# A change to a kernel

A Trainium2 kernel in Tile for eight cores. Each change is traced through the code before it is run; then its result is given, and at the end why.

## The inputs

From the reference program:

~~~python
kernel_name = 'mk_adaln_d1_jaxref_r4_60af2d'
~~~

The reference program's inputs, by name, type and shape, before any split over the cores:

~~~text
L0_attn_x: bfloat16 [4, 2048, 256]
L0_attn_Wq: bfloat16 [256, 256]
L0_attn_Wk: bfloat16 [256, 256]
L0_attn_Wv: bfloat16 [256, 256]
L0_attn_Wo: bfloat16 [256, 256]
L0_attn_bo: bfloat16 [256]
L0_attn_proj: bfloat16 [16, 64, 16]
L0_ffn_router_prob: bfloat16 [4, 512, 4]
L0_ffn_norm_w: bfloat16 [256]
L0_ffn_norm_b: bfloat16 [256]
L0_ffn_q_w: bfloat16 [256, 256]
L0_ffn_q_b: bfloat16 [256]
L0_ffn_k_w: bfloat16 [256, 256]
L0_ffn_k_b: bfloat16 [256]
L0_ffn_v_w: bfloat16 [256, 256]
L0_ffn_v_b: bfloat16 [256]
L0_ffn_o_w: bfloat16 [256, 256]
L0_ffn_o_b: bfloat16 [256]
L0_c: bfloat16 [4, 256]
L0_wmod: bfloat16 [256, 1536]
~~~

## The kernel

This version passes the check below. Parts that the changes do not touch are left out, as marked.

~~~python
import numpy as np
import ml_dtypes
import concourse.bass as bass
from concourse import mybir
from concourse.libnrt import (
    TRN2_NUM_CORES_PER_NODE,
    PhysicalAddress,
    get_dma_mask_from_physical,
    logical_to_physical_core_id,
)
BF = mybir.dt.bfloat16
F32 = mybir.dt.float32
ALU = mybir.AluOpType
ACTF = mybir.ActivationFunctionType
AX = mybir.AxisListType
ET = mybir.EngineType
GAMMA = 0.7
DEN_MAX = 1.0e36
RDEN_MAX = 1.4e32
EPS_F = 1e-6
EPS_LN = 1e-5
QBLOCKS = [(0, 512), (512, 256), (768, 128), (896, 128)]
def input_shard_spec():
    return {
        "L0_attn_x": (("core_a", "core_b"), "hbm", None),
        "L0_c": (("core_a", "core_b"), None),
    }
def _const_bf16():
    ident = np.eye(128, dtype=np.float32)
# ... lines 30 to 42 left out
def _const_f32():
# ... lines 44 to 58 left out
    return out
def _phys(rank_logical, node_id_4):
    return logical_to_physical_core_id(rank_logical, node_id_4, trn_type="TRN2")
def _engines(src, dst, count):
    free = get_dma_mask_from_physical(src, dst)
    mine = [e for e in range(16) if free >> e & 1][:count]
    return sum(1 << e for e in mine), len(mine)
def kernel(tc, ins, outs):
    nc = tc.nc
    out = outs[0]
    node = TRN2_NUM_CORES_PER_NODE
    cb_t = nc.inline_tensor(_const_bf16(), name="cst_b")
    cf_t = nc.inline_tensor(_const_f32(), name="cst_f")
    IN = {k.replace("L0_", ""): v for k, v in ins.items()}
    NB = len(QBLOCKS)
# ... lines 74 to 77 left out
    ):
        KVloc = sb.tile([128, 8, 33], F32, name="KVloc")
        KVrem = sb.tile([128, 8, 33], F32, name="KVrem")
        KL = [sb.tile([128, 4, 512], BF, name=f"KL{g}") for g in range(2)]
        KR = [sb.tile([128, 4, 512], BF, name=f"KR{g}") for g in range(2)]
        VL = [sb.tile([128, 4, 8, 64], BF, name=f"VL{g}") for g in range(2)]
        VR = [sb.tile([128, 4, 8, 64], BF, name=f"VR{g}") for g in range(2)]
        OUTS = [sb.tile([128, n // 128, 256], BF, name=f"OUT{j}") for j, (_, n) in enumerate(QBLOCKS)]
        OREC = [nc.dram_tensor(f"orec{j}", [8, n // 128, 128, 256], BF) for j, (_, n) in enumerate(QBLOCKS)]
# ... lines 87 to 91 left out
        with coll as cc:
            s_kv, s_g0, s_g1 = cc.sems[:3]
            s_out = cc.sems[3:]
            def big(name="big"):
                return ps.tile([128, 1024], F32, tag="big", name=name)
            def mm(name="mm"):
                return ps.tile([128, 512], F32, tag="mm", name=name)
            def mmb(name="mmb"):
                return ps.tile([128, 512], BF, tag="mm", name=name)
            def acc(name="acc"):
                return ps.tile([128, 512], F32, tag="acc", name=name)
            ones_b = sb.tile([128, 128], BF, name="ones_b")
            nc.vector.memset(ones_b[:], 1.0)
            def keep_warm(n, src=None, dst=None):
                if dst is None:
                    dst = acc("warm")[:]
                for _ in range(n):
                    nc.tensor.matmul(dst, ones_b[:], WU if src is None else src, start=True, stop=True)
            nc.scalar.preload_act_table_set("natural_log_exp_and_others")
            X = sb.tile([128, 8, 256], BF, name="X")
            xv = IN["attn_x"][0].rearrange("(t p) d -> p t d", p=128)
            CBI = sb.tile([128, 128], BF, name="CBI")
            CB = sb.tile([128, 1066], BF, name="CB")
            CF = sb.tile([128, 527], F32, name="CF")
            WN = {}
            def load_w(eng, key):
                t = sb.tile([128, 2, 256], BF, name="wn_" + key)
                eng.dma_start(out=t[:], in_=IN[key].rearrange("(c p) d -> p c d", p=128))
                WN[key] = t
            nc.sync.dma_start(out=X[:, 0:4, :], in_=xv[:, 0:4, :])
            WM = sb.tile([128, 2, 1536], BF, name="WM")
            wmv = IN["wmod"].rearrange("(k p) n -> p k n", p=128)
            nc.gpsimd.dma_start(out=WM[:, :, 0:512], in_=wmv[:, :, 0:512])
            cT = sb.tile([128, 2], BF, name="cT")
# ... lines 126 to 129 left out
            PJ = sb.tile([128, 8, 16], BF, name="PJ")
# ... lines 131 to 141 left out
            BO = sb.tile([128, 256], BF, name="BO")
            OB = sb.tile([128, 256], BF, name="OB")
            nc.sync.dma_start(out=BO[:], in_=IN["attn_bo"][:].unsqueeze(0).to_broadcast([128, 256]))
            NWC = sb.tile([128, 2], BF, name="NWC")
            NBC = sb.tile([128, 2], BF, name="NBC")
# ... lines 147 to 151 left out
            QBb = sb.tile([128, 4], BF, name="QBb")
            VBb = sb.tile([128, 4], BF, name="VBb")
# ... lines 154 to 156 left out
            for a in range(2):
                for du in range(2):
                    nc.sync.dma_start(out=QBb[a * 64 + du * 32:a * 64 + du * 32 + 32, :], in_=qbv[a])
                nc.sync.dma_start(out=VBb[a * 64:a * 64 + 32, :], in_=vbv[a])
            ident = CBI[:]
            IND = CB[:, 0:1024]
            IND8 = CB[:, 1024:1032]
# ... lines 164 to 166 left out
            PJN = sb.tile([128, 2, 4, 128], BF, name="PJN")
            nc.vector.memset(PJN[:], 0.0)
            epsT = sb.tile([128, 1], F32, name="epsT")
            nc.vector.memset(epsT[:], EPS_LN)
            ST = {}
            for nm in ("K", "Q"):
                ST[nm] = sb.tile([128, 1024], BF, name="ST" + nm)
            V1 = sb.tile([128, 8, 8, 33], BF, name="V1")
            nc.gpsimd.memset(V1[:, :, :, 32:33], 1.0)
            PJv = PJ[:].rearrange("p (c j) d -> p c j d", c=2)
            for j in range(4):
                for a in range(2):
                    nc.gpsimd.tensor_copy(
                        out=PJN[a * 64:a * 64 + 64, :, j, (2 * j + a) * 16:(2 * j + a) * 16 + 16],
                        in_=PJv[a * 64:a * 64 + 64, :, j, :],
                    )
            order = tc.manual_schedule(engines={ET.PE, ET.Activation, ET.DVE, ET.Pool})
            order.__enter__()
            e0 = sb.tile([128, 2], F32, name="e0")
            sil = sb.tile([128, 2], BF, name="sil")
            WT = {}
            def wtrans(key):
                tp = mmb("tr_w")
                for ic in range(2):
                    for oc in range(2):
                        nc.tensor.transpose(
                            tp[:, ic * 256 + oc * 128:ic * 256 + (oc + 1) * 128],
                            WN[key][:, oc, ic * 128:(ic + 1) * 128], ident,
                        )
                return tp
            def wcopy(key, tp, eng=None):
                t = sb.tile([128, 2, 256], BF, name="wt_" + key)
                if eng is None:
                    nc.scalar.copy(t[:].rearrange("p a b -> p (a b)"), tp[:])
                else:
                    eng.tensor_copy(out=t[:].rearrange("p a b -> p (a b)"), in_=tp[:])
                WT[key] = t
            def rstd(dst, var):
                nc.scalar.activation(dst, var, ACTF.Ln, bias=epsT[:])
                nc.scalar.activation(dst, dst, ACTF.Exp, scale=-0.5)
            st6 = sb.tile([128, 8, 6], F32, name="st6")
            mv = sb.tile([128, 8, 2], F32, name="mv")
            rs = sb.tile([128, 8], F32, name="rs")
            xh = sb.tile([128, 8, 256], BF, name="xh", tag="xh")
            hT = [sb.tile([128, 1024], BF, name=f"hT{c}") for c in range(2)]
            MC = sb.tile([128, 4], F32, name="MC")
            def stats(g):
                for t in range(4 * g, 4 * g + 4):
                    nc.vector.bn_stats(st6[:, t, :], X[:, t, :])
                for t in range(4 * g, 4 * g + 4):
                    nc.vector.bn_aggr(mv[:, t, :], st6[:, t, :])
            def xhat(g):
                for t in range(4 * g, 4 * g + 4):
                    nc.vector.tensor_scalar(
                        xh[:, t, :], X[:, t, :], mv[:, t, 0:1], rs[:, t:t + 1], ALU.subtract, ALU.mult
                    )
            def trans_h(g):
                tps = [mmb("tr_h") for c in range(2)]
                for i in range(4):
                    for c in range(2):
                        nc.tensor.transpose(
                            tps[c][:, i * 128:(i + 1) * 128], xh[:, 4 * g + i, c * 128:(c + 1) * 128], ident
                        )
                return tps
            def copy_h(g, c, tps):
                nc.scalar.activation(
                    hT[c][:, g * 512:(g + 1) * 512], tps[c][:], ACTF.Identity,
                    bias=MC[:, c:c + 1], scale=MC[:, 2 + c:3 + c],
                )
            PD = [sb.tile([128, 512], BF, name=f"PD{c}") for c in range(2)]
            MX = {n: sb.tile([128, 8, 16], F32, name="MX" + n) for n in "KQ"}
            NN = {n: sb.tile([128, 8, 16], F32, name="NN" + n) for n in "KQ"}
            FT = {n: [sb.tile([128, 1024], BF, name=f"FT{n}{c}") for c in range(2)] for n in "KQ"}
            SQA = sb.tile([128, 8, 1024], BF, name="SQA", tag="EQ")
            WU = SQA[:, 4, 0:512]
            nc.vector.memset(WU, 0.0)
            SQ = {"K": [SQA[:, 0, :], SQA[:, 1, :]], "Q": [SQA[:, 2, :], SQA[:, 3, :]]}
            def proj_mm(n, g):
                w = WT["attn_W" + n.lower()]
                pp = [acc("pT") for c in range(2)]
                for c in range(2):
                    for ic in range(2):
                        nc.tensor.matmul(
                            pp[c][:], w[:, ic, c * 128:(c + 1) * 128], hT[ic][:, g * 512:(g + 1) * 512],
                            start=(ic == 0), stop=(ic == 1),
                        )
                return pp
            def proj_copy(n, g, pp):
                sl = slice(g * 512, (g + 1) * 512)
                for c in range(2):
                    nc.scalar.activation(FT[n][c][:, sl], pp[c][:], ACTF.Copy, scale=0.25)
                    nc.gpsimd.tensor_tensor(SQ[n][c][:, sl], FT[n][c][:, sl], FT[n][c][:, sl], ALU.mult)
            def norms(n, g):
                nn = mm("nn")
                for i in range(4):
                    t = 4 * g + i
                    for c in range(2):
                        nc.tensor.matmul(
                            nn[:, i * 16:(i + 1) * 16].rearrange("p (u c h) -> p c u h", u=2, c=2)[:, c],
                            SQ[n][c][:, t * 128:(t + 1) * 128], IND8, start=True, stop=True,
                        )
                nc.scalar.copy(NN[n][:, 4 * g:4 * g + 4, :], nn[:, 0:64].rearrange("p (t h) -> p t h", h=16))
            HALF = (slice(0, 64), slice(64, 128))
            SWAP = (0, 1, 4, 5, 2, 3, 6, 7)
            def xw_tile(n, t, banks, stop):
                for c in range(2):
                    for u in range(2):
                        nc.tensor.matmul(
                            banks[u][:, c * 256:(c + 1) * 256], FT[n][c][HALF[u], t * 128:(t + 1) * 128],
                            PD[c][HALF[u], u * 256:(u + 1) * 256], start=True, stop=stop, skip_group_check=True,
                        )
            def pass1K(t):
                b = big("xw1")
                xw_tile("K", t, [b[:, 0:512], b[:, 512:1024]], True)
                nc.vector.tensor_reduce(
                    MX["K"][:, t, :], b[:].rearrange("p (h m) -> p h m", m=64), AX.X, ALU.max
                )
            def pass1Q(t):
                bs = [acc("xw1"), mm("xw1")]
                xw_tile("Q", t, bs, True)
                for u in range(2):
                    nc.vector.tensor_reduce(
                        MX["Q"][:, t, u * 8:(u + 1) * 8], bs[u][:].rearrange("p (h m) -> p h m", m=64), AX.X, ALU.max
                    )
            SHB = {}
            for n in "KQ":
                for g in range(2):
                    if n == "K":
                        SHB[n, g] = SQA[:, 5, g * 512:(g + 1) * 512].rearrange("p (i k) -> p i k", k=128)
                    else:
                        SHB[n, g] = sb.tile([128, 4, 128], BF, name=f"SHB{n}{g}")
                    if n == "K":
                        nc.gpsimd.memset(SHB[n, g][:], 0.0)
            def shift_a(n, g):
                sh = wk.tile([128, 4, 16], F32, name="sh")
                nc.gpsimd.tensor_tensor(
                    sh[:], MX[n][:, 4 * g:4 * g + 4, :], NN[n][:, 4 * g:4 * g + 4, :], ALU.add
                )
                sv = SHB[n, g][:]
                for r in (0, 64) if n == "K" else (0, 32, 64, 96):
                    nc.gpsimd.tensor_copy(out=sv[:, :, r:r + 16], in_=sh[:])
                for r in (0, 64) if n == "K" else (0, 32, 64, 96):
                    nc.gpsimd.tensor_tensor(sv[:, :, r + 16:r + 32], sh[:], sv[:, :, r:r + 16], ALU.subtract)
            def shift_b(n, g):
                tp = mmb("tr_s")
                for i in range(4):
                    nc.tensor.transpose(tp[:, i * 128:(i + 1) * 128], SHB[n, g][:, i, :], ident)
                nc.scalar.copy(ST[n][:, g * 512:(g + 1) * 512], tp[:])
            def vproj(t2):
                p = mm("vp")
                for u in range(2):
                    t = 2 * t2 + u
                    for ic in range(2):
                        nc.tensor.matmul(
                            p[:, u * 256:(u + 1) * 256], hT[ic][:, t * 128:(t + 1) * 128], WT["attn_Wv"][:, ic, :],
                            start=(ic == 0), stop=(ic == 1),
                        )
                nc.scalar.copy(
                    V1[:, 2 * t2:2 * t2 + 2, :, 0:32], p[:].rearrange("p (t r d) -> p t r d", t=2, d=32)
                )
            EK = {}
            def pass2K(t):
                b = big("xw2")
                banks = [b[:, 0:512], b[:, 512:1024]]
                xw_tile("K", t, banks, False)
                for u in range(2):
                    rows = HALF[u]
                    nc.tensor.matmul(
                        banks[u], ST["K"][rows, t * 128:(t + 1) * 128], IND[rows, u * 512:(u + 1) * 512],
                        start=False, stop=True, skip_group_check=True,
                    )
                EK[t] = wk.tile([128, 1024], BF, name="ek")
                nc.scalar.activation(EK[t][:], b[:], ACTF.Exp)
            def kvmm(t):
                for p in range(8):
                    b = SWAP[p]
                    nc.tensor.matmul(
                        kvacc[:, p * 33:p * 33 + 33], EK[t][:, b * 128:(b + 1) * 128], V1[:, t, p, :],
                        start=(t == 0 and p == 0), stop=(t == 7 and p == 7), skip_group_check=True,
                    )
            MR = sb.tile([128, 4, 256], F32, name="MR")
            SBr = MR[:, 1, :]
            CB1 = sb.tile([128, 256], F32, name="CB1")
            X1 = sb.tile([128, 8, 256], F32, name="X1")
            BHL = sb.tile([64, 256], BF, name="BHL")
            blo = wk.tile([128, 256], F32, name="sg", bufs=1)
            BOG = sb.tile([128, 256], F32, name="BOG")
            def modr(s):
                mr = mm("modr")
                for k in range(2):
                    nc.tensor.matmul(
                        mr[:], silb[:, k, :], WM[:, k, 512 + s * 512:1024 + s * 512],
                        start=(k == 0), stop=(k == 1),
                    )
                nc.scalar.copy(MR[:, 2 * s:2 * s + 2, :].rearrange("p a b -> p (a b)"), mr[:])
            def clamp(i, name, eng):
                dst = sb.tile([128, 256], F32, name=name)
                sg = wk.tile([128, 256], F32, name="sg", bufs=1)
                ab = wk.tile([128, 256], F32, name="ab", bufs=1)
                eng.tensor_scalar(sg[:], MR[:, i, :], 0.0, 2.0, ALU.is_ge, ALU.mult)
                eng.tensor_scalar(sg[:], sg[:], -1.0, None, ALU.add)
                eng.tensor_tensor(ab[:], sg[:], MR[:, i, :], ALU.mult)
                eng.tensor_scalar(ab[:], ab[:], 0.25, None, ALU.max)
                eng.tensor_tensor(dst[:], sg[:], ab[:], ALU.mult)
                return dst
            NWM = sb.tile([128, 4], F32, name="NWM")
            NBM = sb.tile([128, 4], F32, name="NBM")
            nwf = sb.tile([128, 2], F32, name="nwf")
            QB = sb.tile([128, 4], F32, name="QB")
            WD = {}
            def wdup(key):
                tp = wtrans(key)
                t = sb.tile([128, 2, 512], BF, name="wd_" + key)
                tv = t[:].rearrange("p c (a u d) -> p (c a) u d", u=2, d=32)
                src = tp[:].rearrange("p (a d) -> p a d", d=32)
                for u in range(2):
                    nc.vector.tensor_copy(out=tv[:, :, u, :], in_=src)
                WD[key] = t
            keep_warm(9)
            nc.scalar.activation(e0[:], cT[:], ACTF.Exp, scale=-1.0)
            stats(0)
            rstd(rs[:, 0:4], mv[:, 0:4, 1])
            nc.vector.tensor_scalar(e0[:], e0[:], 1.0, None, ALU.add)
            nc.vector.reciprocal(e0[:], e0[:])
            nc.vector.tensor_tensor(sil[:], cT[:], e0[:], ALU.mult)
            tpk = wtrans("attn_Wk")
            xhat(0)
            wcopy("attn_Wk", tpk)
            th = trans_h(0)
            mc = acc("modc")
            for i in range(4):
                for k in range(2):
# ... lines 399 to 402 left out
            nc.vector.tensor_copy(out=MC[:, 0:2], in_=mc[:, 0:2])
            nc.vector.tensor_scalar(MC[:, 2:4], mc[:, 2:4], 1.0, None, ALU.add)
            stats(1)
            copy_h(0, 0, th)
            tpp = ps.tile([128, 2048], BF, tag="big", name="tr_p")
# ... lines 408 to 420 left out
            th = trans_h(1)
            pass1K(0)
            copy_h(1, 0, th)
            copy_h(1, 1, th)
            pass1K(1)
            pp = proj_mm("K", 1)
            tpq = wtrans("attn_Wq")
            proj_copy("K", 1, pp)
            norms("K", 0)
            pass1K(2)
            wcopy("attn_Wq", tpq)
            silb = sb.tile([128, 2, 128], BF, name="silb")
            for k in range(2):
                nc.gpsimd.tensor_copy(out=silb[:, k, :], in_=sil[:, k:k + 1].to_broadcast([128, 128]))
            pass1K(3)
            shift_a("K", 0)
            pp = proj_mm("Q", 0)
            pass1K(4)
            proj_copy("Q", 0, pp)
            norms("K", 1)
            tpv = wtrans("attn_Wv")
            wcopy("attn_Wv", tpv)
            shift_b("K", 0)
            pass1K(5)
            pp = proj_mm("Q", 1)
            proj_copy("Q", 1, pp)
            pass1K(6)
            vproj(0)
            kvacc = acc("kvacc")
            pass2K(0)
            pass1K(7)
            shift_a("K", 1)
            norms("Q", 0)
            vproj(1)
            pass2K(1)
            kvmm(0)
            pass1Q(0)
            shift_b("K", 1)
            modr(0)
            pass2K(2)
            kvmm(1)
            pass1Q(1)
            modr(1)
            nc.gpsimd.tensor_scalar(CB1[:], MR[:, 2, :], 1.0, None, ALU.add)
            norms("Q", 1)
            pass2K(3)
# ... lines 467 to 476 left out
            pass1Q(4)
            shift_b("Q", 0)
            GA = clamp(0, "GA", nc.gpsimd)
            pass2K(6)
            kvmm(5)
            pass1Q(5)
            nc.vector.tensor_copy(out=nwf[:], in_=NWC[:])
            for s in range(2):
                nc.vector.tensor_tensor(NWM[:, 2 * s:2 * s + 2], NWC[:], CF[:, 2 * s:2 * s + 2], ALU.mult)
                nc.vector.tensor_tensor(NBM[:, 2 * s:2 * s + 2], NBC[:], CF[:, 2 * s:2 * s + 2], ALU.mult)
            nc.vector.tensor_copy(out=QB[:], in_=QBb[:])
            pass2K(7)
            kvmm(6)
            pass1Q(6)
            vs = mm("vs")
            for t in range(8):
                nc.tensor.matmul(
                    vs[:, 0:264], ones_b[:], V1[:, t, :, :].rearrange("p a b -> p (a b)"),
                    start=(t == 0), stop=(t == 7),
                )
            kvf = KVloc[:].rearrange("p a b -> p (a b)")
            nc.vector.tensor_scalar(kvf, vs[:, 0:264], EPS_F, None, ALU.mult)
            kvmm(7)
            nc.vector.tensor_tensor(kvf, kvf, kvacc[:, 0:264], ALU.add)
            pass1Q(7)
            shift_a("Q", 1)
            NE = 16
            def pair_send(transfers, sem):
                for arm in tc.SwitchCoreId([ET.Pool], n=4 * node):
                    lg = arm.logical
                    base = lg - lg % 8
                    me = arm.pa.phys
                    dst = _phys(base + ((lg % 8) ^ 1), arm.node_id_4)
                    mask, cnt = _engines(me, dst, NE)
                    assert cnt == NE, cnt
                    pa = PhysicalAddress.from_phys(dst)
                    for o, i in transfers:
                        cc.remote_dma(o, i, remote_sem=sem, pid=pa.pnc, routing_id=pa.rid, dma_engine_mask=mask)
            pair_send([(KVrem[:], KVloc[:])], s_kv)
            EQ = sb.tile([128, 8, 1024], BF, name="EQ", tag="EQ")
            def pass2Q(g, p2):
                sl = slice(g * 512, (g + 1) * 512)
                b = big("xwq")
                for i in range(2):
                    p = 2 * p2 + i
                    c, rows = p // 4, slice(32 * (p % 4), 32 * (p % 4) + 32)
                    nc.tensor.matmul(
                        b[:, i * 512:(i + 1) * 512], PD[c][rows, (p % 4) * 128:(p % 4 + 1) * 128],
                        FT["Q"][c][rows, sl], start=True, stop=False, skip_group_check=True,
                    )
                for i in range(2):
                    p = 2 * p2 + i
                    k, rows = SWAP[p], slice(32 * (p % 4), 32 * (p % 4) + 32)
                    nc.tensor.matmul(
                        b[:, i * 512:(i + 1) * 512], IND[rows, k * 128:(k + 1) * 128],
                        ST["Q"][rows, sl], start=False, stop=True, skip_group_check=True,
                    )
                nc.scalar.activation(
                    EQ[:, 2 * p2:2 * p2 + 2, sl], b[:].rearrange("p (a b) -> p a b", a=2), ACTF.Exp
                )
            pass2Q(0, 0)
            wdup("ffn_k_w")
            pass2Q(0, 1)
            nw2 = sb.tile([128, 2], F32, name="nw2")
            nc.vector.tensor_tensor(nw2[:], nwf[:], nwf[:], ALU.mult)
            KW2 = sb.tile([128, 2, 512], BF, name="KW2", tag="kw2")
            for ic in range(2):
                nc.vector.scalar_tensor_tensor(
                    KW2[:, ic, :], WD["ffn_k_w"][:, ic, :], nw2[:, ic:ic + 1], WD["ffn_k_w"][:, ic, :],
                    ALU.mult, ALU.mult,
                )
            nc.vector.memset(WD["ffn_k_w"][:].rearrange("p c (a u d) -> p (c a) u d", u=2, d=32)[:, :, 1, :], 0.0)
            shift_b("Q", 1)
            pass2Q(0, 2)
            sgp = mm("sig")
            for p in range(4):
                for ic in range(2):
                    nc.tensor.matmul(
                        sgp[:, p:p + 1], KW2[:, ic, p * 128:(p + 1) * 128], ones_b[:, 0:1],
                        start=(ic == 0), stop=(ic == 1),
                    )
# ... lines 558 to 563 left out
            SGK = sb.tile([128, 8], F32, name="SGK")
            nc.vector.tensor_copy(out=SGK[:], in_=sgp[:, 0:8])
            KBI = sb.tile([128, 4], F32, name="KBI")
            nc.vector.tensor_scalar(KBI[:], SGK[:, 0:4], 1e-30, None, ALU.add)
            pass2Q(0, 3)
            nc.scalar.activation(KBI[:], KBI[:], ACTF.Ln)
            nc.scalar.activation(KBI[:], KBI[:], ACTF.Exp, scale=0.5)
            nc.gpsimd.tensor_tensor(BOG[:], BO[:], GA[:], ALU.mult)
            nc.gpsimd.memset(BHL[:], 0.0)
            nc.gpsimd.tensor_copy(out=BHL[0:1, :], in_=BOG[0:1, :])
            nc.gpsimd.tensor_copy(out=blo[32:33, :], in_=BOG[32:33, :])
            nc.gpsimd.tensor_copy(out=BHL[32:33, :], in_=BOG[32:33, :])
            nc.gpsimd.tensor_tensor(BHL[32:33, :], blo[32:33, :], BHL[32:33, :], ALU.subtract)
            for g in range(2):
                nc.gpsimd.memset(VL[g][:, :, :, 32:64], 1.0)
            cc.wait_inc(s_kv, NE, acquire=[KVrem[:]])
            wdup("ffn_q_w")
            pass2Q(1, 0)
            nc.vector.scalar_tensor_tensor(KBI[:], KBI[:], coef, SGK[:, 4:8], ALU.mult, ALU.subtract)
            WOG = sb.tile([128, 2, 256], BF, name="WOG")
            tp = wtrans("attn_Wo")
            for ic in range(2):
                nc.vector.tensor_tensor(WOG[:, ic, :], tp[:, ic * 256:(ic + 1) * 256], GA[:], ALU.mult)
            pass2Q(1, 1)
            KVB = sb.tile([128, 8, 34], BF, name="KVB")
            KVE = sb.tile([128, 8, 34], BF, name="KVE")
            nc.vector.tensor_tensor(KVloc[:], KVloc[:], KVrem[:], ALU.add)
            nc.vector.tensor_tensor(
                KVB[:, :, 0:32], KVloc[:, :, 0:32], M2[:, 0:32].unsqueeze(1).to_broadcast([128, 8, 32]), ALU.mult
            )
            nc.vector.tensor_tensor(
                KVB[:, :, 32:34], KVloc[:, :, 32:33].to_broadcast([128, 8, 2]),
                M2[:, 32:34].unsqueeze(1).to_broadcast([128, 8, 2]), ALU.mult,
            )
            nc.vector.tensor_scalar(
                KVE[:].rearrange("p a b -> p (a b)"), KVB[:].rearrange("p a b -> p (a b)"), EPS_F, None, ALU.mult
            )
            H2 = sb.tile([128, 8, 256], F32, name="H2")
            Y2 = sb.tile([128, 8, 256], BF, name="Y2", tag="xh")
            sa1 = sb.tile([128, 8, 6], F32, name="sa1")
            ma1 = sb.tile([128, 8, 2], F32, name="ma1")
            ra1 = sb.tile([128, 8], F32, name="ra1")
            sa2 = sb.tile([128, 8, 6], F32, name="sa2")
            ma2 = sb.tile([128, 8, 2], F32, name="ma2")
            ra2 = sb.tile([128, 8], F32, name="ra2")
            XN = [[sb.tile([128, 512], BF, name=f"XN{g}{c}") for c in range(2)] for g in range(2)]
            QA = sb.tile([128, 4, 1024], BF, name="QA")
            WOS = {}
            AT = {}
            def nd(g, h):
                a = big("nd")
                for u in range(2):
                    t, o = 4 * g + 2 * h + u, 512 * u
                    for p in range(8):
                        nc.tensor.matmul(
                            a[:, o + p * 34:o + (p + 1) * 34], EQ[:, p, t * 128:(t + 1) * 128], KVB[:, p, :],
                            start=(p == 0), stop=False, skip_group_check=True,
                        )
                    nc.tensor.matmul(
                        a[:, o:o + 272], ones_b[:], KVE[:].rearrange("p a b -> p (a b)"),
                        start=False, stop=True, skip_group_check=True,
                    )
                av = a[:].rearrange("p (u f) -> p u f", u=2)[:, :, 0:272].rearrange("p u (r f) -> p u r f", f=34)
                dn = wk.tile([128, 2, 8, 2], F32, name="dn")
                nc.vector.tensor_scalar(dn[:], av[:, :, :, 32:34], 64.0 * EPS_F, None, ALU.add)
                nc.vector.reciprocal(dn[:], dn[:])
                at = wk.tile([128, 2, 256], BF, name="at")
                for u in range(2):
                    nc.vector.tensor_tensor(
                        at[:, u, :].rearrange("p (r a d) -> p r a d", a=2, d=16),
                        av[:, u, :, 0:32].rearrange("p r (a d) -> p r a d", a=2),
                        dn[:, u, :, :].unsqueeze(3).to_broadcast([128, 8, 2, 16]), ALU.mult,
                    )
                AT[g, h] = at
            def wo(g, h):
                tp = mmb("tr_a")
                for u in range(2):
                    for c in range(2):
                        nc.tensor.transpose(
                            tp[:, u * 256 + c * 128:u * 256 + (c + 1) * 128],
                            AT[g, h][:, u, c * 128:(c + 1) * 128], ident,
                        )
                aT = wk.tile([128, 2, 256], BF, name="aT")
                nc.scalar.copy(aT[:].rearrange("p a b -> p (a b)"), tp[:])
                w = acc("wo")
                for u in range(2):
                    t, o = 4 * g + 2 * h + u, w[:, u * 256:(u + 1) * 256]
                    nc.tensor.matmul(o, ident, X[:, t, :], start=True, stop=False)
                    nc.tensor.matmul(o, ones_b[0:64, :], BHL[:], start=False, stop=False)
                    for c in range(2):
                        nc.tensor.matmul(
                            o, aT[:, u, c * 128:(c + 1) * 128], WOG[:, c, :], start=False, stop=(c == 1)
                        )
                WOS[g, h] = w
            def x1copy(g, h):
                nc.scalar.copy(
                    X1[:, 4 * g + 2 * h:4 * g + 2 * h + 2, :].rearrange("p a b -> p (a b)"), WOS[g, h][:]
                )
            def x1(t):
                g, h, u = t // 4, t % 4 // 2, t % 2
                return WOS[g, h][:, u * 256:(u + 1) * 256] if g == 0 else X1[:, t, :]
            def back_a(t):
                nc.vector.bn_stats(sa1[:, t, :], x1(t))
                nc.vector.bn_aggr(ma1[:, t, :], sa1[:, t, :])
            def back_b(t):
                nc.vector.scalar_tensor_tensor(
                    H2[:, t, :], x1(t), ma1[:, t, 0:1], CB1[:], ALU.subtract, ALU.mult
                )
            def back_c(t):
                nc.vector.scalar_tensor_tensor(
                    H2[:, t, :], H2[:, t, :], ra1[:, t:t + 1], SBr, ALU.mult, ALU.add
                )
                nc.vector.bn_stats(sa2[:, t, :], H2[:, t, :])
                nc.vector.bn_aggr(ma2[:, t, :], sa2[:, t, :])
            def back_d(t, on_act=False):
                if on_act:
                    nm = wk.tile([128, 1], F32, name="nm")
                    nc.vector.scalar_tensor_tensor(
                        nm[:], ma2[:, t, 0:1], -1.0, ra2[:, t:t + 1], ALU.mult, ALU.mult
                    )
                    nc.scalar.activation(Y2[:, t, :], H2[:, t, :], ACTF.Identity, bias=nm[:], scale=ra2[:, t:t + 1])
                else:
                    nc.vector.tensor_scalar(
                        Y2[:, t, :], H2[:, t, :], ma2[:, t, 0:1], ra2[:, t:t + 1], ALU.subtract, ALU.mult
                    )
            def trans_y(g, c, on_act):
                tp = mmb("tr_y")
                for i in range(4):
                    nc.tensor.transpose(
                        tp[:, i * 128:(i + 1) * 128], Y2[:, 4 * g + i, c * 128:(c + 1) * 128], ident
                    )
                j = 2 * g + c
                if on_act:
                    nc.scalar.activation(
                        XN[g][c][:], tp[:], ACTF.Identity, bias=NBM[:, j:j + 1], scale=NWM[:, j:j + 1]
                    )
                else:
                    nc.vector.tensor_scalar(
                        XN[g][c][:], tp[:], NWM[:, j:j + 1], NBM[:, j:j + 1], ALU.mult, ALU.add
                    )
            def kq(g, p, i, on_act):
                key = ("ffn_k_w", "ffn_q_w")[i]
                m = mm("qk1") if g else (acc("qk0")[:] if i == 0 else big("qk0")[:, 0:512])
                for ic in range(2):
                    nc.tensor.matmul(
                        m[:], WD[key][:, ic, p * 128:(p + 1) * 128], XN[g][ic][:], start=(ic == 0), stop=(ic == 1)
                    )
                if i == 1:
                    nc.vector.tensor_scalar(QA[:, p, g * 512:(g + 1) * 512], m[:], QB[:, p:p + 1], qlim, ALU.add, ALU.max)
                elif on_act:
                    nc.scalar.activation(KL[g][:, p, :], m[:], ACTF.Identity, bias=KBI[:, p:p + 1])
                else:
                    nc.vector.tensor_scalar(KL[g][:, p, :], m[:], KBI[:, p:p + 1], None, ALU.add)
            def vv(g, i, on_act):
                m = mm("v2")
                for ic in range(2):
                    nc.tensor.matmul(
                        m[:, 0:256], XN[g][ic][:, i * 128:(i + 1) * 128], WT["ffn_v_w"][:, ic, :],
                        start=(ic == 0), stop=(ic == 1),
                    )
                src = m[:, 0:256].rearrange("p (h d) -> p h d", d=32)
                if on_act:
                    nc.scalar.copy(VL[g][:, i, :, 0:32], src)
                else:
                    nc.vector.tensor_copy(out=VL[g][:, i, :, 0:32], in_=src)
            def send_group(g):
                pair_send([(KR[g][:], KL[g][:]), (VR[g][:], VL[g][:])], (s_g0, s_g1)[g])
            def recv_group(g):
                cc.wait_inc((s_g0, s_g1)[g], 2 * NE, acquire=[KR[g][:], VR[g][:]])
            nd(0, 0)
            pass2Q(1, 2)
            nd(0, 1)
            wo(0, 0)
            pass2Q(1, 3)
            wcopy("ffn_v_w", wtrans("ffn_v_w"), nc.vector)
            wo(0, 1)
            back_a(0)
            back_a(1)
            back_b(0)
            back_b(1)
            nd(1, 0)
            back_a(2)
            back_a(3)
            rstd(ra1[:, 0:4], ma1[:, 0:4, 1])
            back_b(2)
            back_b(3)
            x1copy(0, 0)
            x1copy(0, 1)
            nd(1, 1)
            wo(1, 0)
            for t in range(4):
                back_c(t)
            rstd(ra2[:, 0:4], ma2[:, 0:4, 1])
            wo(1, 1)
            x1copy(1, 0)
            for t in range(4):
                back_d(t, t % 2 == 1)
            x1copy(1, 1)
            trans_y(0, 0, True)
            trans_y(0, 1, False)
            for p in range(4):
                kq(0, p, 0, True)
                kq(0, p, 1, True)
                vv(0, p, True)
                back_a(4 + p)
            send_group(0)
            for t in range(4, 8):
                back_b(t)
            rstd(ra1[:, 4:8], ma1[:, 4:8, 1])
            for t in range(4, 8):
                back_c(t)
            def late_group(i):
                if i == 5:
                    rstd(ra2[:, 4:8], ma2[:, 4:8, 1])
                if i == 4:
                    recv_group(0)
                if i == 6:
                    for t in range(4, 8):
                        back_d(t)
                if i in (9, 10):
                    trans_y(1, i - 9, False)
                if 12 <= i < 20:
                    kq(1, (i - 12) // 2, i % 2, False)
                    if i % 2:
                        vv(1, (i - 12) // 2, False)
                if i == 19:
                    send_group(1)
                if i == 21:
                    recv_group(1)
            OT = sb.tile([128, 4, 1024], BF, name="OT")
            PART = [sb.tile([128, 512], F32, name=f"PART{p}") for p in range(4)]
            OWS = []
            RC = []
            FLG = [sb.tile([128, 8 * (NB - 1)], F32, name="FLG0"), sb.tile([128, 8], F32, name="FLG1")]
            for t in FLG:
                nc.gpsimd.memset(t[:], 1.0)
            def out_weights():
                late = sb.tile([128, 1], BF, name="late")
                gate = nc.gpsimd.tensor_copy(out=late[:], in_=QA[:, 3, 1023:1024])
                with tc.issue_after(gate.ins):
                    nc.gpsimd.memset(OT[:], 0.0)
                    out_weights_body()
            def out_weights_body():
                GB = clamp(3, "GB", nc.gpsimd)
                GBM = [sb.tile([128, 256], F32, name=f"GBM{s}") for s in range(2)]
                for s in range(2):
                    nc.gpsimd.tensor_tensor(GBM[s][:], GB[:], CF[:, 15 + s * 256:15 + (s + 1) * 256], ALU.mult)
                    OWS.append(sb.tile([128, 4, 256], BF, name=f"OWS{s}"))
                    RC.append(sb.tile([128, 256], F32, name=f"RC{s}"))
                OWN = sb.tile([128, 2, 512], BF, name="OWN", tag="kw2")
# ... lines 814 to 833 left out
                VBB = sb.tile([128, 4, 128], BF, name="VBB")
# ... lines 835 to 850 left out
            LATE = [(0, 1, i) for i in range(4)] + [(1, 1, i) for i in range(4)]
            steps = []
            def add_steps(j, p, kbs, first, last, kind):
                n = QBLOCKS[j][1]
                m = 512 // n
                for i in range(0, len(kbs), m):
                    steps.append(
                        dict(j=j, p=p, kbs=kbs[i:i + m], start=first and i == 0,
                             stop=last and i + m >= len(kbs), kind=kind)
                    )
# ... lines 861 to 885 left out
            def emit_exp(st):
                P = wk.tile([128, 1024], BF, name="P", bufs=3)
                nc.scalar.activation(P[:], st["b"][:], ACTF.Exp, scale=0.0625)
                st["P"] = P
            def emit_pv(st):
# ... lines 891 to 911 left out
                R = wk.tile([128, 512], F32, name="R")
# ... lines 913 to 923 left out
            def check_range(fl):
                m = fl.shape[-1]
                ok = wk.tile([128, m], F32, name="ok")
# ... lines 927 to 930 left out
                okm = wk.tile([128, 1], BF, name="okm")
# ... lines 932 to 934 left out
                bad = wk.tile([128, 1], mybir.dt.int32, name="bad")
                nc.vector.tensor_scalar(bad[0:1, :], cnt[0:1, 0:1], 127.5, None, ALU.is_lt)
                return bad
            def redo_if(bad, blocks):
                FBE = [ET.PE, ET.Activation, ET.DVE]
# ... lines 940 to 957 left out
            def true_max(q0, p, eng):
# ... lines 959 to 968 left out
                for ab in range(2):
                    rows = slice(ab * 64, ab * 64 + 32)
                    mx = wk.tile([128, 4], F32, name="mx")
# ... lines 972 to 983 left out
                    dd = wk.tile([128, 3], F32, name="dd")
                    Pt = []
                    for u in range(2):
                        P = wk.tile([128, 1024], BF, name="P", bufs=3)
# ... lines 988 to 995 left out
                    for u in range(2):
                        nc.vector.tensor_scalar(Pt[u][:], Pt[u][:], dd[:, 2:3], None, ALU.mult)
                        PT = wk.tile([128, 1024], BF, name="ek")
# ... lines 999 to 1016 left out
            def out_rows(j):
                q0, n = QBLOCKS[j]
                g = q0 // 512
                for i in range(n // 128):
                    m = mm("op")
                    for p in range(4):
                        nc.tensor.matmul(
                            m[:, 0:256], OT[:, p, q0 + i * 128:q0 + (i + 1) * 128], OWS[g][:, p, :],
                            start=(p == 0), stop=(p == 3),
                        )
                    nc.vector.tensor_tensor(OUTS[j][:, i, :], m[:, 0:256], X1[:, q0 // 128 + i, :], ALU.add)
            def send_block(j):
                q0, n = QBLOCKS[j]
                NEO = 16
                for arm in tc.SwitchCoreId([ET.Pool], n=4 * node):
# ... lines 1032 to 1034 left out
                    if r == 0:
                        total = sum(
                            _engines(_phys(lg + s, arm.node_id_4), dst, NEO)[1] for s in range(1, 8)
                        )
                        cc.wait_inc(s_out[j], total, acquire=[OREC[j][:]])
                        continue
                    mask, cnt = _engines(arm.pa.phys, dst, NEO)
# ... lines 1042 to 1054 left out
            KD = sb.tile([128, 8192], BF, name="KD", tag="EQ")
# ... lines 1056 to 1085 left out
~~~

## The check

Each version is built for the chip and then run in the instruction-level simulator with its race detector on. The run must end, and the outputs must be finite and agree with the reference within bounds. A version can fail by a data race, a semaphore race, a deadlock, NaN or inf, wrong values, a read of memory that it has not written, or a refusal by the build. The simulator fills memory that was never written with NaN and refuses most reads of bytes that still belong to an earlier tile. Tile gives a tile its slot at its first write; tiles of one tag take their slots in the order in which the code first writes them, while other ready work may be reordered; a deadlock over slots is found when the kernel is built.

## Change 1, to the kernel above

~~~diff
--- before.py
+++ after.py
@@ -173,6 +173,8 @@
                 ST[nm] = sb.tile([128, 1024], BF, name="ST" + nm)
             V1 = sb.tile([128, 8, 8, 33], BF, name="V1")
             nc.gpsimd.memset(V1[:, :, :, 32:33], 1.0)
+            for g in range(2):
+                nc.gpsimd.memset(VL[g][:, :, :, 32:64], 1.0)
             PJv = PJ[:].rearrange("p (c j) d -> p c j d", c=2)
             for j in range(4):
                 for a in range(2):
@@ -303,10 +305,13 @@
                     sh[:], MX[n][:, 4 * g:4 * g + 4, :], NN[n][:, 4 * g:4 * g + 4, :], ALU.add
                 )
                 sv = SHB[n, g][:]
-                for r in (0, 64) if n == "K" else (0, 32, 64, 96):
-                    nc.gpsimd.tensor_copy(out=sv[:, :, r:r + 16], in_=sh[:])
-                for r in (0, 64) if n == "K" else (0, 32, 64, 96):
-                    nc.gpsimd.tensor_tensor(sv[:, :, r + 16:r + 32], sh[:], sv[:, :, r:r + 16], ALU.subtract)
+                k = 64 if n == "K" else 32
+                sv = sv.rearrange("p i (r k) -> p i r k", k=k)
+                bc = [128, 4, 128 // k, 16]
+                nc.gpsimd.tensor_copy(out=sv[:, :, :, 0:16], in_=sh[:].unsqueeze(2).to_broadcast(bc))
+                nc.gpsimd.tensor_tensor(
+                    sv[:, :, :, 16:32], sh[:].unsqueeze(2).to_broadcast(bc), sv[:, :, :, 0:16], ALU.subtract
+                )
             def shift_b(n, g):
                 tp = mmb("tr_s")
                 for i in range(4):
@@ -382,6 +387,18 @@
                 for u in range(2):
                     nc.vector.tensor_copy(out=tv[:, :, u, :], in_=src)
                 WD[key] = t
+            NE = 16
+            def pair_send(transfers, sem):
+                for arm in tc.SwitchCoreId([ET.Pool], n=4 * node):
+                    lg = arm.logical
+                    base = lg - lg % 8
+                    me = arm.pa.phys
+                    dst = _phys(base + ((lg % 8) ^ 1), arm.node_id_4)
+                    mask, cnt = _engines(me, dst, NE)
+                    assert cnt == NE, cnt
+                    pa = PhysicalAddress.from_phys(dst)
+                    for o, i in transfers:
+                        cc.remote_dma(o, i, remote_sem=sem, pid=pa.pnc, routing_id=pa.rid, dma_engine_mask=mask)
             keep_warm(9)
             nc.scalar.activation(e0[:], cT[:], ACTF.Exp, scale=-1.0)
             stats(0)
@@ -440,8 +457,10 @@
             norms("K", 1)
             tpv = wtrans("attn_Wv")
             wcopy("attn_Wv", tpv)
+            modr(0)
+            pass1K(5)
+            modr(1)
             shift_b("K", 0)
-            pass1K(5)
             pp = proj_mm("Q", 1)
             proj_copy("Q", 1, pp)
             pass1K(6)
@@ -456,11 +475,9 @@
             kvmm(0)
             pass1Q(0)
             shift_b("K", 1)
-            modr(0)
             pass2K(2)
             kvmm(1)
             pass1Q(1)
-            modr(1)
             nc.gpsimd.tensor_scalar(CB1[:], MR[:, 2, :], 1.0, None, ALU.add)
             norms("Q", 1)
             pass2K(3)
@@ -479,6 +496,7 @@
             GA = clamp(0, "GA", nc.gpsimd)
             pass2K(6)
             kvmm(5)
+            wcopy("ffn_v_w", wtrans("ffn_v_w"))
             pass1Q(5)
             nc.vector.tensor_copy(out=nwf[:], in_=NWC[:])
             for s in range(2):
@@ -498,21 +516,9 @@
             nc.vector.tensor_scalar(kvf, vs[:, 0:264], EPS_F, None, ALU.mult)
             kvmm(7)
             nc.vector.tensor_tensor(kvf, kvf, kvacc[:, 0:264], ALU.add)
+            pair_send([(KVrem[:], KVloc[:])], s_kv)
             pass1Q(7)
             shift_a("Q", 1)
-            NE = 16
-            def pair_send(transfers, sem):
-                for arm in tc.SwitchCoreId([ET.Pool], n=4 * node):
-                    lg = arm.logical
-                    base = lg - lg % 8
-                    me = arm.pa.phys
-                    dst = _phys(base + ((lg % 8) ^ 1), arm.node_id_4)
-                    mask, cnt = _engines(me, dst, NE)
-                    assert cnt == NE, cnt
-                    pa = PhysicalAddress.from_phys(dst)
-                    for o, i in transfers:
-                        cc.remote_dma(o, i, remote_sem=sem, pid=pa.pnc, routing_id=pa.rid, dma_engine_mask=mask)
-            pair_send([(KVrem[:], KVloc[:])], s_kv)
             EQ = sb.tile([128, 8, 1024], BF, name="EQ", tag="EQ")
             def pass2Q(g, p2):
                 sl = slice(g * 512, (g + 1) * 512)
@@ -546,7 +552,6 @@
                     ALU.mult, ALU.mult,
                 )
             nc.vector.memset(WD["ffn_k_w"][:].rearrange("p c (a u d) -> p (c a) u d", u=2, d=32)[:, :, 1, :], 0.0)
-            shift_b("Q", 1)
             pass2Q(0, 2)
             sgp = mm("sig")
             for p in range(4):
@@ -574,10 +579,9 @@
             nc.gpsimd.tensor_copy(out=blo[32:33, :], in_=BOG[32:33, :])
             nc.gpsimd.tensor_copy(out=BHL[32:33, :], in_=BOG[32:33, :])
             nc.gpsimd.tensor_tensor(BHL[32:33, :], blo[32:33, :], BHL[32:33, :], ALU.subtract)
-            for g in range(2):
-                nc.gpsimd.memset(VL[g][:, :, :, 32:64], 1.0)
+            wdup("ffn_q_w")
+            shift_b("Q", 1)
             cc.wait_inc(s_kv, NE, acquire=[KVrem[:]])
-            wdup("ffn_q_w")
             pass2Q(1, 0)
             nc.vector.scalar_tensor_tensor(KBI[:], KBI[:], coef, SGK[:, 4:8], ALU.mult, ALU.subtract)
             WOG = sb.tile([128, 2, 256], BF, name="WOG")
@@ -612,6 +616,8 @@
             AT = {}
             def nd(g, h):
                 a = big("nd")
+                if (g, h) == (0, 0):
+                    keep_warm(5, dst=a[:, 0:512])
                 for u in range(2):
                     t, o = 4 * g + 2 * h + u, 512 * u
                     for p in range(8):
@@ -635,7 +641,14 @@
                         dn[:, u, :, :].unsqueeze(3).to_broadcast([128, 8, 2, 16]), ALU.mult,
                     )
                 AT[g, h] = at
-            def wo(g, h):
+            def wo_x(g, h):
+                w = acc("wo")
+                for u in range(2):
+                    t, o = 4 * g + 2 * h + u, w[:, u * 256:(u + 1) * 256]
+                    nc.tensor.matmul(o, ident, X[:, t, :], start=True, stop=False, skip_group_check=True)
+                    nc.tensor.matmul(o, ones_b[0:64, :], BHL[:], start=False, stop=False, skip_group_check=True)
+                WOS[g, h] = w
+            def wo_t(g, h):
                 tp = mmb("tr_a")
                 for u in range(2):
                     for c in range(2):
@@ -645,16 +658,15 @@
                         )
                 aT = wk.tile([128, 2, 256], BF, name="aT")
                 nc.scalar.copy(aT[:].rearrange("p a b -> p (a b)"), tp[:])
-                w = acc("wo")
+                AT[g, h] = aT
+            def wo(g, h):
                 for u in range(2):
-                    t, o = 4 * g + 2 * h + u, w[:, u * 256:(u + 1) * 256]
-                    nc.tensor.matmul(o, ident, X[:, t, :], start=True, stop=False)
-                    nc.tensor.matmul(o, ones_b[0:64, :], BHL[:], start=False, stop=False)
+                    o = WOS[g, h][:, u * 256:(u + 1) * 256]
                     for c in range(2):
                         nc.tensor.matmul(
-                            o, aT[:, u, c * 128:(c + 1) * 128], WOG[:, c, :], start=False, stop=(c == 1)
-                        )
-                WOS[g, h] = w
+                            o, AT[g, h][:, u, c * 128:(c + 1) * 128], WOG[:, c, :],
+                            start=False, stop=(c == 1), skip_group_check=True,
+                        )
             def x1copy(g, h):
                 nc.scalar.copy(
                     X1[:, 4 * g + 2 * h:4 * g + 2 * h + 2, :].rearrange("p a b -> p (a b)"), WOS[g, h][:]
@@ -662,19 +674,25 @@
             def x1(t):
                 g, h, u = t // 4, t % 4 // 2, t % 2
                 return WOS[g, h][:, u * 256:(u + 1) * 256] if g == 0 else X1[:, t, :]
-            def back_a(t):
-                nc.vector.bn_stats(sa1[:, t, :], x1(t))
-                nc.vector.bn_aggr(ma1[:, t, :], sa1[:, t, :])
-            def back_b(t):
-                nc.vector.scalar_tensor_tensor(
-                    H2[:, t, :], x1(t), ma1[:, t, 0:1], CB1[:], ALU.subtract, ALU.mult
-                )
-            def back_c(t):
-                nc.vector.scalar_tensor_tensor(
-                    H2[:, t, :], H2[:, t, :], ra1[:, t:t + 1], SBr, ALU.mult, ALU.add
-                )
-                nc.vector.bn_stats(sa2[:, t, :], H2[:, t, :])
-                nc.vector.bn_aggr(ma2[:, t, :], sa2[:, t, :])
+            def back_a(ts):
+                for t in ts:
+                    nc.vector.bn_stats(sa1[:, t, :], x1(t))
+                for t in ts:
+                    nc.vector.bn_aggr(ma1[:, t, :], sa1[:, t, :])
+            def back_b(ts):
+                for t in ts:
+                    nc.vector.scalar_tensor_tensor(
+                        H2[:, t, :], x1(t), ma1[:, t, 0:1], CB1[:], ALU.subtract, ALU.mult
+                    )
+            def back_c(ts):
+                for t in ts:
+                    nc.vector.scalar_tensor_tensor(
+                        H2[:, t, :], H2[:, t, :], ra1[:, t:t + 1], SBr, ALU.mult, ALU.add
+                    )
+                for t in ts:
+                    nc.vector.bn_stats(sa2[:, t, :], H2[:, t, :])
+                for t in ts:
+                    nc.vector.bn_aggr(ma2[:, t, :], sa2[:, t, :])
             def back_d(t, on_act=False):
                 if on_act:
                     nm = wk.tile([128, 1], F32, name="nm")
@@ -730,33 +748,36 @@
                 pair_send([(KR[g][:], KL[g][:]), (VR[g][:], VL[g][:])], (s_g0, s_g1)[g])
             def recv_group(g):
                 cc.wait_inc((s_g0, s_g1)[g], 2 * NE, acquire=[KR[g][:], VR[g][:]])
+            pass2Q(1, 2)
+            wo_x(0, 0)
+            wo_x(0, 1)
+            pass2Q(1, 3)
             nd(0, 0)
-            pass2Q(1, 2)
             nd(0, 1)
+            wo_t(0, 0)
             wo(0, 0)
-            pass2Q(1, 3)
-            wcopy("ffn_v_w", wtrans("ffn_v_w"), nc.vector)
+            wo_t(0, 1)
             wo(0, 1)
-            back_a(0)
-            back_a(1)
-            back_b(0)
-            back_b(1)
             nd(1, 0)
-            back_a(2)
-            back_a(3)
+            back_a((0, 1))
+            back_b((0, 1))
+            back_a((2, 3))
             rstd(ra1[:, 0:4], ma1[:, 0:4, 1])
-            back_b(2)
-            back_b(3)
+            back_b((2, 3))
             x1copy(0, 0)
             x1copy(0, 1)
             nd(1, 1)
+            wo_x(1, 0)
+            wo_x(1, 1)
+            wo_t(1, 0)
             wo(1, 0)
-            for t in range(4):
-                back_c(t)
+            back_c(range(4))
             rstd(ra2[:, 0:4], ma2[:, 0:4, 1])
+            wo_t(1, 1)
             wo(1, 1)
             x1copy(1, 0)
-            for t in range(4):
+            keep_warm(14, dst=mm("warm")[:])
+            for t in (1, 3, 0, 2):
                 back_d(t, t % 2 == 1)
             x1copy(1, 1)
             trans_y(0, 0, True)
@@ -765,13 +786,12 @@
                 kq(0, p, 0, True)
                 kq(0, p, 1, True)
                 vv(0, p, True)
-                back_a(4 + p)
+                if p % 2:
+                    back_a((3 + p, 4 + p))
             send_group(0)
-            for t in range(4, 8):
-                back_b(t)
+            back_b(range(4, 8))
             rstd(ra1[:, 4:8], ma1[:, 4:8, 1])
-            for t in range(4, 8):
-                back_c(t)
+            back_c(range(4, 8))
             def late_group(i):
                 if i == 5:
                     rstd(ra2[:, 4:8], ma2[:, 4:8, 1])
~~~

### Trace

1. The hunks, in order.
 - VL memsets move to the start (columns 32:64 of VL0 and VL1).
 - shift_a uses two 4-D broadcast Pool operations in place of loops.
 - pair_send is defined earlier.
 - modr(0) and modr(1) move up around pass1K(5), with shift_b("K", 0) after them (tag mm, MR).
 - wcopy("ffn_v_w") moves up and goes to ScalarE (tag mm).
 - The KVloc send moves before pass1Q(7).
 - shift_b("Q", 1) and wdup("ffn_q_w") move to just before the s_kv wait.
 - nd(0, 0) gets five warming matmuls into its own tile.
 - wo splits into wo_x (residual and bias), wo_t (transposes) and wo (product), with skip_group_check.
 - back_a, back_b and back_c take lists.
 - pass2Q(1, 2) and pass2Q(1, 3) run before nd, 14 warming matmuls go to an mm tile, and back_d runs in the order 1, 3, 0, 2.

2. VL: the memset writes columns 32:64, and vv writes 0:32. The ranges are disjoint, and send_group comes after both, so the send reads fully written tiles.

3. shift_a, K: k=64 and bc=[128,4,2,16]; r=0 writes 0:16 and r=1 writes 64:80, then the residuals go to 16:32 and 80:96. For Q, k=32 gives starts 0, 32, 64, 96. These are the old ranges. All operands are SBUF, which Pool may read, and partitions stay in dim 0. The subtraction reads the rounded copy after it is written; Tile orders that dependence.

4. modr: does silb exist by then? `nc.gpsimd.tensor_copy(out=silb[:, k, :]` stands before pass1K(3), earlier than modr(0). MR rows 0:2 and 2:4 are written before CB1 and GA read them. Each modr fills one mm bank with one k=0,1 group and is copied out at once.

5. Send: kvf receives its last write at `nc.vector.tensor_tensor(kvf, kvf, kvacc[:, 0:264], ALU.add)`, and the send follows it. It still adds NE=16 to s_kv, and the wait is still for NE. The later DVE write of KVloc is after the wait and depends on the send's read. The semaphore arithmetic is unchanged.

6. shift_b("Q", 1) writes ST["Q"] columns 512:1024. Only pass2Q(1, *) reads them, and the first is after it. shift_a("Q", 1) precedes it. wdup("ffn_q_w") finishes before kq. The early ffn_v_w copy is read only by vv.

7. acc slots: wo_x(0, 0) and wo_x(0, 1) hold two tiles. wo_x(1, 0) comes after back_b((0, 1)) and x1copy(0, 0), the last readers of WOS[0, 0]; wo_x(1, 1) comes after back_b((2, 3)) and x1copy(0, 1). The pool's buf count is in left-out lines; with two slots the order has no cycle. kq(0, 0, 0) takes acc after both group-1 x1copies. AT is replaced by aT only after the transposes read the old tile.

8. nd(0, 0): the warming matmuls write columns 0:512, bank 0 of a, with start. Then nd's p=0 matmul has start=True in that bank and clears its bits, so p=1..7 overwrite their columns at t=0 offsets 34..271, and KVE adds. No warming value is read, as only columns 0:272 of each bank are used. The mm warming tile is never read.

9. wo_x: w is [128, 512] F32, 2048 bytes, one bank. Trip u=0: `nc.tensor.matmul(o, ident, X[:, t, :], start=True, ...)` writes columns 0:256, then BHL adds there. Trip u=1: the X matmul with start=True writes columns 256:512. The Trainium skill's PSUM page says a first_mm matmul clears the bits, not the data, over the whole 2 KiB bank on the quadrants it writes. M is 128, so all four quadrants. After u=1, the bits are clear on 0:256 and set on 256:512.

10. Does anything set those bits again before wo? wo_x(0, 1) writes another tile, and wo_t writes an mm tile. So wo(0, 0), u=0, c=0, with start=False, meets clear bits and overwrites columns 0:256; X + bias is lost. c=1 then adds. For u=1, both matmuls add properly. Previously u=0 finished its c=0,1 products before u=1's start, so only the data had to survive. skip_group_check silences the group check and does not alter the flags.

11. By hand for (0, 0): t=0 gets attention times WOG only; t=1 is right. For (0, 1), t=2 loses and t=3 is right. For (1, 0) and (1, 1), t=4 and t=6 lose. x1copy carries this to X1, which out_rows adds to OUTS. Even token tiles thus lack the input residual, a large finite error, and the normalised data for the FFN is wrong too.

12. A test of that reading against other printed lines. kvmm uses start only for t=0, p=0, and nd only for p=0; both need the bank-wide clear for their other columns, since earlier tiles of those tags left bits set. But xw_tile with stop=False issues start=True for c=0 and c=1 in one bank, after which the shift matmul adds over all 512 columns. By the same rule c=0's half would be replaced by the shift alone. That would damage half of the K features, and this version passes. Either the loss there stays inside the bounds, since attention over many keys is a small term beside the residual, or the simulator's clear is narrower. The printed lines do not settle it, so some doubt remains. nd weighs for the bank-wide clear, because stale bits would corrupt its denominators.

13. Lists: back_a((3 + p, 4 + p)) at p=1 gives 4, 5 and at p=3 gives 6, 7, all copied to X1 earlier. rstd of ma1 columns 0:4 follows back_a((2, 3)). back_d in the order 1, 3, 0, 2 covers 0..3 once, before trans_y. nothing there reads an unwritten value.

14. Weighing: slots, semaphores, operands and first writes hold. The one fault met is the second start in wo_x's bank, which makes wo overwrite the residual of the even tiles on every schedule. The forecast is finite wrong values, with doubt only from xw_tile's use of the same pattern.

Verdict before the run: it gives wrong values (chance of passing: 35 in 100).

### Result

The version deadlocked.

~~~text
concourse.bass_interp.DeadlockException: Deadlock detected!
Tile EQ_1287 (needed by I-1293, InstActivation from kernel.py::540) is waiting for a slot of tag 'EQ' (without tag= or offset=, a tile's tag is its name) of pool 'sb' (bufs=1); all of that tag's slots are held by SQA_213.
Tile xwq_1314 (needed by I-1315, InstMatmult from kernel.py::529) is waiting for a slot of tag 'big' of pool 'ps' (bufs=2); all of that tag's slots are held by xwq_1288, xwq_1302.
If the tiles on a line above must be live at the same time, raise bufs= for their tag or give some of them another tag.
Core 0, ins I-1307, InstActivation from kernel.py::540 deadlocked waiting for instruction I-1293, InstActivation from kernel.py::540 to start in instruction I-1307
Core 0, ins I-1316, InstMatmult from kernel.py::529 deadlocked waiting for instruction I-1315, InstMatmult from kernel.py::529 to start in instruction I-1316
Core 0, ins I-1317, InstMatmult from kernel.py::536 deadlocked waiting for instruction I-1316, InstMatmult from kernel.py::529 to start in instruction I-1317
Core 0, ins I-1317, InstMatmult from kernel.py::536 deadlocked waiting for instruction I-1315, InstMatmult from kernel.py::529 to start in instruction I-1317
Core 0, ins I-1318, InstMatmult from kernel.py::536 deadlocked waiting for instruction I-1317, InstMatmult from kernel.py::536 to start in instruction I-1318
Core 0, ins I-1319, InstActivation from kernel.py::540 deadlocked waiting for instruction I-1317, InstMatmult from kernel.py::536 to complete in instruction I-1319
Core 0, ins I-1319, InstActivation from kernel.py::540 deadlocked waiting for instruction I-1318, InstMatmult from kernel.py::536 to complete in instruction I-1319
Core 0, ins I-1319, InstActivation from kernel.py::540 deadlocked waiting for instruction I-1307, InstActivation from kernel.py::540 to start in instruction I-1319
Core 0, ins I-1321, InstMatmult from kernel.py::559 deadlocked waiting for instruction I-1318, InstMatmu
~~~

## Trying a fix

The message says that EQ_1287 waits for the one slot of tag 'EQ', held by SQA_213; the 'big' line and the PE waits, cut at the end, follow from it. WU is `SQA[:, 4, 0:512]`, and keep_warm reads it by default. The change adds `keep_warm(5, dst=a[:, 0:512])` in nd(0, 0) and `keep_warm(14, ...)` after wo(1, 1). Both stand behind the pass2Q matmuls on PE. SQA cannot go before they run. The pass2Q activations need its slot for EQ, and later pass2Q matmuls need those activations to free xwq_1288 and xwq_1302: a cycle. A repair must give both late calls a moving operand outside SQA. hT[0] has its own slot and columns 0:512 written by copy_h. Steps 9 and 10 name a separate fault in wo_x, mended by one start over both halves.

~~~diff
--- before.py
+++ after.py
@@ -618,5 +618,5 @@
                 a = big("nd")
                 if (g, h) == (0, 0):
-                    keep_warm(5, dst=a[:, 0:512])
+                    keep_warm(5, src=hT[0][:, 0:512], dst=a[:, 0:512])
                 for u in range(2):
                     t, o = 4 * g + 2 * h + u, 512 * u
@@ -644,7 +644,11 @@
             def wo_x(g, h):
                 w = acc("wo")
+                t = 4 * g + 2 * h
+                nc.tensor.matmul(
+                    w[:], ident, X[:, t:t + 2, :].rearrange("p a b -> p (a b)"),
+                    start=True, stop=False, skip_group_check=True,
+                )
                 for u in range(2):
-                    t, o = 4 * g + 2 * h + u, w[:, u * 256:(u + 1) * 256]
-                    nc.tensor.matmul(o, ident, X[:, t, :], start=True, stop=False, skip_group_check=True)
+                    o = w[:, u * 256:(u + 1) * 256]
                     nc.tensor.matmul(o, ones_b[0:64, :], BHL[:], start=False, stop=False, skip_group_check=True)
                 WOS[g, h] = w
@@ -777,5 +781,5 @@
             wo(1, 1)
             x1copy(1, 0)
-            keep_warm(14, dst=mm("warm")[:])
+            keep_warm(14, src=hT[0][:, 0:512], dst=mm("warm")[:])
             for t in (1, 3, 0, 2):
                 back_d(t, t % 2 == 1)
~~~

With no reader of SQA left after pass1 and shift_b("K", 1), its slot frees before EQ's first write and the cycle opens. The wo_x start now writes all 512 columns of the bank, so every later product adds, however wide the clear is. SBUF and PSUM totals stay the same. The risks are a later slot cycle over acc or mm, whose counts are in left-out lines, and a left-out reuse of hT. The printed order shows neither. Chance of passing: 83 in 100.

The patched version passed the check.

The run confirms that the deadlock is gone; the patched version was not run on a chip. The patch cures the fault. It gives up no order and no part of the change: the warming calls stay, with another operand. The try's "must" is too strong, since leaving out the two late calls would open the cycle too, at the price of that part of the change. The `wo_x` hunk was not tested alone. `xw_tile` still issues `start=True` for both values of `c` in one bank before the `stop=False` accumulation of `pass2K`, a further place to mend.

## Why change 1 failed

`SQA` and `EQ` share `tag="EQ"`, and a tile's slot stays held until its last access. The message gives the slot count and the holder; the code gives the tag. The message does not name the readers, but the earlier version passed, and apart from the two late `keep_warm` calls, which read `WU`, the diff puts no access to `SQA` behind the first write of `EQ`. Before the change the only printed call, `keep_warm(9)`, came ahead of `EQ`.

The fault in `wo_x` has its own rule, from the Trainium skill's PSUM page: a start clears the written-bits of its whole bank on the quadrants it writes, so two groups still open there cannot both use it. The old `wo` was protected because the first half was complete before the second half's start.

On a chip. The build stops while the instructions are being ordered, so no program exists and nothing reaches a chip.

The trace in hindsight. Step 8 missed the fault: it followed only the destination, and its "No warming value is read" is true of the output but says nothing of the operand. The source was never checked, though the default `WU if src is None else src` is printed. Step 7 examined only the acc slots, so step 14's claim that slots hold was unfounded, and false. The forecast of finite wrong values failed with it, since the version deadlocked before any output existed.

Steps 9 to 11 follow the skill page's bank-wide clear correctly. That second fault was never seen alone: the failing build stopped first, and the patched version mends it along with the deadlock, by one start over all 512 columns. Step 12's concern about `xw_tile` stays open. Both the original kernel and the patched version pass with the repeated start, and no run shows why.

Step 5 treats `cc.wait_inc` as a wait that orders the DVE write. It only declares the count; the add into `KVloc` waits because it reads the acquired `KVrem`.

To carry over. When a change adds a late call to a helper with a default operand, resolve that default to its tile and tag. If a later tile that needs the same slot is first written before the call in code order, check whether that write, through slots and engine order, holds the call back.
